# Conditioned time-mix attention with decay, Laplacian step and routed eight-expert MLP

A Trainium2 kernel in raw Bass, and a series of changes to it. Each change is traced through the code, then its result is given.

The kernel runs eight batches through one software pipeline: in the body of b, the engines work on attention of batch b, on the last chunk's normalisation, the output product and the residual of batch b - 1, and on the Laplacian step and router of batch b - 2. TensorE writes eight PSUM banks (LOW and HIGH), ScalarE evacuates and activates, VectorE mixes, masks, normalises and routes, GpSimd multiplies the gate into zt and scatters rows, and the sync engine issues most loads and stores. Many SBUF tensors share bytes: xw is overlaid by mix_hi and mix_lo, lv and lq are parts of att, and the experts' tensors are allocated over the closed attention memory. Only counting semaphores order the engines; `Step.at(per, k)` turns a batch and a position in it into the value to wait for. A second phase then loads the scattered rows of two experts at a time, multiplies them by split weights and adds the gated results into the output.

## The inputs

The reference program's inputs, by name, type and shape:

~~~text
x: float32 [8, 512, 512]
itok_B_0_30: int32 [8]
condB_zX: float32 [8]
condB_zY: float32 [8]
condB_zR: float32 [8]
L0_cond_weights: float32 [32, 512, 512]
L0_attn_time_maa_k: float32 [1, 1, 512]
L0_attn_time_maa_v: float32 [1, 1, 512]
L0_attn_time_maa_r: float32 [1, 1, 512]
L0_attn_time_maa_g: float32 [1, 1, 512]
L0_attn_time_decay: float32 [16, 1]
L0_attn_time_faaaa: float32 [16, 1]
L0_attn_Wr: float32 [512, 512]
L0_attn_Wk: float32 [512, 512]
L0_attn_Wv: float32 [512, 512]
L0_attn_Wg: float32 [512, 512]
L0_attn_Wo: float32 [512, 512]
L0_attn_ln_w: float32 [512]
L0_attn_ln_b: float32 [512]
L0_ffn_Wr: float32 [512, 8]
L0_ffn_br: float32 [8]
L0_ffn_W1: float32 [8, 512, 512]
L0_ffn_b1: float32 [8, 512]
L0_ffn_W2: float32 [8, 512, 512]
L0_ffn_b2: float32 [8, 512]
~~~

## The kernel

This version passes the check below. Parts that the changes do not touch are left out, as marked.

~~~python
from contextlib import ExitStack
import numpy as np
import concourse.bass as bass
from concourse import mybir
F32 = mybir.dt.float32
F32R = mybir.dt.float32r
I32 = mybir.dt.int32
ACT = mybir.ActivationFunctionType
ALU = mybir.AluOpType
AX = mybir.AxisListType
P = 128
B, T, D = 8, 512, 512
KT = D // P
H, N = 16, 32
G = P // N
E = 8
CAP = B * T // E
EW = D + 4
META_GATE, META_TOKEN = D, D + 1
TRASH_ROWS = 2 * CAP
GN_EPS = 1e-5 * 64
HUGE_RATE = 1e30
PV_, PK_, PR_, PG_ = range(4)
RING = 4
C_ID, C_TRI, C_BLK, C_LAG, C_GT, C_Q = (128 * i for i in range(6))
C_TAIL = 6 * 128
C_PRI = C_TAIL + 1
C_EOFF = C_PRI + E
C_TOK = C_EOFF + E
C_TRASH = C_TOK + KT
CW = C_TRASH + 2 * KT
# ... lines 32 to 43 left out
    def __init__(self, reg, off):
        self.reg, self.off = reg, off
    def __sub__(self, k):
        return Step(self.reg, self.off - k)
    def __add__(self, k):
        return Step(self.reg, self.off + k)
    def at(self, per, k):
        return self.reg * per + (self.off * per + k)
    def exists(self):
        return not isinstance(self.reg, int) or 0 <= self.reg + self.off < B
    def index(self):
        return self.reg + self.off
def wait(eng, sem, value):
    if isinstance(value, int) and value <= 0:
        return
    eng.wait_ge(sem, value)
def build(nc, x, subj, zxyr, wcond, maa, wproj, wo, decay_heads, decay_rows, bonus, ln_wb, router_w,
          router_b, w1, b1, w2, b2, consts, out):
    slots = nc.dram_tensor("slots", (2 * B * T, EW), F32).ap()
    ctx, attention_memory, experts_memory = ExitStack(), ExitStack(), ExitStack()
    with ctx:
        def sb(name, shape, dt=F32):
            return ctx.enter_context(nc.sbuf_tensor(name, shape, dt))
        def sb_a(name, shape, dt=F32):
            return attention_memory.enter_context(nc.sbuf_tensor(name, shape, dt))
        def sb_e(name, shape, dt=F32):
            return experts_memory.enter_context(nc.sbuf_tensor(name, shape, dt))
        def sem(name):
            return ctx.enter_context(nc.semaphore(name))
# ... lines 73 to 102 left out
        with ExitStack() as overlaid:
            xw = overlaid.enter_context(nc.sbuf_tensor("xw", [P, 2, KT, T], F32))
        mix_hi = sb_a("mix_hi", [P, RING, T], F32R)
        mix_lo = sb_a("mix_lo", [P, RING, T], F32R)
        hs = sb_a("hs", [P, KT, T + 1])
        kr = sb_a("kr", [P, 2, KT, T])
        v_sb = sb_a("v_sb", [P, KT, D])
        decay = sb_a("decay", [P, KT, G, P])
        att = sb_a("att", [P, KT, G * P])
        rbd = sb_a("rbd", [P, KT, G, P])
        rdec = sb_a("rdec", [P, 2, KT, P])
        kdec = sb_a("kdec", [P, D])
        state = sb_a("state", [P, 2, KT, P])
        st_new = kdec
        st_old = sb_a("st_old", [P, D])
# ... lines 118 to 124 left out
        lv, lq = att[:, 0:2, :], att[:, 2:4, :]
        lh = rdec[:].rearrange("p c g q -> p c (g q)")
        dut = lh
        p_raw = (att[:], zt[:], x1h[:, 0:KT, :], kr[:, 1, :, :])
        attention_memory.close()
        w_raw = sb_e("w_raw", [P, 2, 2, KT, D])
        w_hi = sb_e("w_hi", [P, 2, 2, KT, D], F32R)
        sb_e("under_wo_sb", [P, KT, D])
        rows_sb = sb_e("rows_sb", [P, 2, KT * EW])
        w_lo = sb_e("w_lo", [P, 2, 2, KT, D], F32R)
        xt_hi = sb_e("xt_hi", [P, KT, CAP], F32R)
        xt_lo = sb_e("xt_lo", [P, KT, CAP], F32R)
        ht = sb_e("ht", [P, KT, CAP])
        ht_hi = sb_e("ht_hi", [P, KT, CAP], F32R)
        ht_lo = sb_e("ht_lo", [P, KT, CAP], F32R)
# ... lines 140 to 142 left out
        bank = [ctx.enter_context(nc.psum_tensor(f"bank{i}", [P, 512], F32)) for i in range(8)]
        LOW, HIGH = bank[:4], bank[4:]
# ... lines 145 to 193 left out
        NR = 31
# ... lines 195 to 218 left out
        N_ZERO = 16 * (E + 2)
        N_TAB = 2 + 2 * H + 3
        n_cst, n_cst2 = 6 * 16, 5 * 16
        def used_wait(eng, b, p, tt):
            if tt < KT - 1:
                wait(eng, s_used, b.at(12, 3 * p + tt + 1))
            else:
                wait(eng, s_proj, b.at(16, 4 * p + 4))
        def after_attention(eng, b):
            if b.exists():
                eng.wait_ge(s_pv, b.at(16, 16))
        def attention_bodies(eng, body):
            for b in range(2):
                body(Step(0, b))
            with eng.Fori(0, B - 3) as i:
                body(Step(i, 2))
            for b in range(B - 1, B + 2):
                body(Step(0, b))
        def load_weights(sp, t, e):
            n = t.index() * 2 + e
            sp.dma_start(w_raw[:, e, 0, :, :],
                         w1[bass.ds(n, 1)].rearrange("a (k p) f -> p (a k) f", p=P)).then_inc(s_we[e], 16)
            sp.dma_start(w_raw[:, e, 1, :, :],
                         w2[bass.ds(n, 1)].rearrange("a (k p) f -> p (a k) f", p=P)).then_inc(s_we[e], 16)
        def load_rows(sp, t, e):
            n = t.index() * 2 + e
            sp.dma_start(rows_sb[:, e, :],
                         slots[bass.ds(n * CAP, CAP)].rearrange("(p r) c -> p (r c)", r=KT)).then_inc(s_ein[e], 16)
            sp.dma_start(b2_sb[:, e, :], b2[bass.ds(n, 1)].to_broadcast([P, D])).then_inc(s_ein[e], 16)
        @block.sync
        def _(sp):
            sp.dma_start(subj_sb[:], subj).then_inc(s_subj, 16)
            sp.dma_start(cst[:], consts).then_inc(s_cst, 16)
            sp.dma_start(rate_h[:, 1, :], decay_heads.to_broadcast([P, H])).then_inc(s_cst, 16)
            sp.dma_start(rate_p[:, 1, :], decay_rows).then_inc(s_cst, 16)
            sp.dma_start(bonus_sb[:], bonus.to_broadcast([P, H])).then_inc(s_cst, 16)
            sp.dma_start(maa_sb[:], maa).then_inc(s_cst, 16)
            sp.dma_start(zs[:], zxyr.to_broadcast([P, 3, B])).then_inc(s_cst, 16)
            sp.wait_ge(s_subj, 16)
            def load_xw(b):
                s = sp.value_load(subj_sb[0:1, bass.ds(b.index(), 1)], min_val=0, max_val=wcond.shape[0] - 1)
                xs = x[bass.ds(b.index(), 1)].rearrange("a (p r) t -> (a p) r t", r=KT)
                ws = wcond[bass.ds(s, 1)].rearrange("a (p r) t -> (a p) r t", r=KT)
                for r in range(KT):
                    if (b - 1).exists():
                        used_wait(sp, b - 1, PG_, r)
                    sp.dma_start(xw[:, 0, r, :], xs[:, r, :]).then_inc(s_xw, 16)
                    sp.dma_start(xw[:, 1, r, :], ws[:, r, :]).then_inc(s_xw, 16)
            load_xw(Step(0, 0))
            sp.dma_start(lnwb[:], ln_wb).then_inc(s_cst2, 16)
            sp.dma_start(rw_sb[:], router_w.rearrange("(k p) e -> p k e", p=P)).then_inc(s_cst2, 16)
            sp.dma_start(rb_sb[:], router_b.to_broadcast([P, E])).then_inc(s_cst2, 16)
            sp.dma_start(b1_sb[:], b1).then_inc(s_cst2, 16)
            sp.dma_start(trash[:], consts[:, C_TOK:C_TOK + KT]).then_inc(s_cst2, 16)
            for p in range(5):
                src = wproj[p] if p < 4 else wo
                dst = p_raw[p] if p < 4 else wo_sb[:]
                sp.dma_start(dst, src.rearrange("(k p) o -> p k o", p=P)).then_inc(s_wp[p], 16)
            sp.wait_ge(s_plo, PR_ + 1)
            def body(b):
                if (b - 1).exists():
                    wait(sp, s_lap, (b - 2).at(20, 20))
                    wait(sp, s_lv, (b - 2).at(4, 4))
                    wait(sp, s_lq, (b - 2).at(4, 4))
                    wait(sp, s_store, (b - 2).at(16, 16))
                    sp.dma_start(x1h[:, 1:KT + 1, :],
                                 x[bass.ds((b - 1).index(), 1)].rearrange("a (p r) t -> (a p) r t", r=KT)
                                 ).then_inc(s_resid, 16)
                    sp.wait_ge(s_x1, (b - 1).at(4, 4))
                    sp.dma_start(out[bass.ds((b - 1).index() * T, T)].rearrange("(p r) t -> p r t", r=KT),
                                 x1h[:, 1:KT + 1, :]).then_inc(s_store, 16)
                    for lo, hi in ((1, 113), (113, P)):
                        sp.dma_start(x1h[lo:hi, 0, :], x1h[lo - 1:hi - 1, KT, :]).then_inc(s_halo, 16)
                    for lo, hi in ((0, 112), (112, P - 1)):
                        sp.dma_start(x1h[lo:hi, KT + 1, :], x1h[lo + 1:hi + 1, 1, :]).then_inc(s_halo, 16)
                    sp.dma_start(x1h[0:1, 0, :], x1h[0:1, 2, :]).then_inc(s_halo, 16)
                    sp.dma_start(x1h[P - 1:P, KT + 1, :], x1h[P - 1:P, KT - 1, :]).then_inc(s_halo, 16)
                if b.exists() and (b + 1).exists():
                    load_xw(b + 1)
# ... lines 298 to 321 left out
        def _(pe):
            def split_product(dst, lhs_hi, lhs_lo, rhs_hi, rhs_lo, start, stop):
                pe.matmul(dst, lhs_hi, rhs_hi, start=start, stop=False)
                pe.matmul(dst, lhs_hi, rhs_lo, start=False, stop=False)
                return pe.matmul(dst, lhs_lo, rhs_hi, start=False, stop=stop)
            def cond_tile(b, m, dst):
                if m == 0:
                    pe.wait_ge(s_xw, b.at(128, 128))
                for r in range(KT):
                    last = pe.matmul(dst[:], xw[:, 0, r, m * P:(m + 1) * P], xw[:, 1, r, :], start=r == 0, stop=r == KT - 1)
                last.then_inc(s_cond, 1)
            def project(b, p, banks, free):
                pe.wait_ge(s_plo, p + 1)
                for tt in range(KT):
                    pe.wait_ge(s_mix, b.at(16, 4 * p + tt + 1))
                    j = (4 * p + tt) % RING
                    for m in range(KT):
# ... lines 339 to 350 left out
            def output_product(b):
                pe.wait_ge(s_wp[4], 16)
                pe.wait_ge(s_z, b.at(4, 4))
                for r in range(KT):
                    nxt = b + 1
                    if nxt.exists():
                        pe.wait_ge(s_pev, nxt.at(16, 4 * PR_ + r + 1))
                    else:
                        wait(pe, s_sd, b.at(4, 4))
                        wait(pe, s_st, b.at(5, 5))
                    for k in range(KT):
                        last = pe.matmul(LOW[r][:], zt[:, k, r * P:(r + 1) * P], wo_sb[:, k, :],
                                         start=k == 0, stop=k == KT - 1)
                    last.then_inc(s_o, 1)
            def logits(b):
                for k in range(KT):
                    if (b + 2).exists():
                        wait(pe, s_pev, (b + 2).at(16, 4 * PG_ + k + 1))
                    elif (b + 1).exists():
                        pe.wait_ge(s_mask, (b + 1).at(16, 16))
# ... lines 371 to 389 left out
            def prefix(b):
                pe.wait_ge(s_rt, b.at(NR, 8))
                if (b + 1).exists():
                    pe.wait_ge(s_x1, (b + 1).at(4, 2))
                pe.matmul(LOW[1][:, 0:E], tri, cnt[:], start=True, stop=False, skip_group_check=True)
                pe.matmul(LOW[1][:, E:2 * E], ones[:], cnt[:], start=False, stop=True,
                          skip_group_check=True).then_inc(s_pre, 1)
            def scores(b, c):
                for g in range(KT):
# ... lines 399 to 402 left out
                    else:
                        pe.wait_ge(s_pev, b.at(16, 4 * PG_ + g + 1))
                    if g == 0:
                        pe.wait_ge(s_rbd, b.at(16, 4 * c + 4))
                    pe.matmul(HIGH[g][:], kr[:, 0, g, c * P:(c + 1) * P],
                              rbd[:, g, :, :].rearrange("p i q -> p (i q)"), start=True,
                              stop=True).then_inc(s_sc, 1)
            def bank_of_state(b, c):
                if c > 0:
                    wait(pe, s_st, b.at(5, (1, 2)[c - 1]))
                elif (b - 1).exists():
                    pe.wait_ge(s_x1, (b - 1).at(4, 3))
                else:
                    pe.wait_ge(s_pev, b.at(16, 4 * PR_ + 3))
            def k_transpose(b, c):
                bank_of_state(b, c)
                for g in range(KT):
                    last = pe.transpose(LOW[2][:, g * P:(g + 1) * P], kr[:, 0, g, c * P:(c + 1) * P], ident)
                last.then_inc(s_ktr, 1)
            def state_product(b, c):
                pe.wait_ge(s_kdec, b.at(3, c + 1))
                for g in range(KT):
                    last = pe.matmul(LOW[2][:, g * P:(g + 1) * P], kdec[:, g * P:(g + 1) * P],
                                     v_sb[:, c, g * P:(g + 1) * P], start=True, stop=True)
                last.then_inc(s_kv, 1)
            def bank_of_y(b, c):
                if c >= 2:
                    pe.wait_ge(s_sd, b.at(4, c - 1))
                elif (b - 2).exists():
                    pe.wait_ge(s_rt, (b - 2).at(NR, 1 if c == 0 else 12))
                elif (b - 1).exists():
                    pe.wait_ge(s_x1, (b - 1).at(4, c + 1))
                else:
                    pe.wait_ge(s_pev, b.at(16, 4 * PR_ + c + 1))
            def from_state(b, c):
                bank_of_y(b, c)
                pe.wait_ge(s_st, b.at(5, (1, 3, 5)[c - 1]))
                pe.wait_ge(s_rdec, b.at(3, c))
                for g in range(KT):
                    last = pe.matmul(LOW[c % 2][:, g * P:(g + 1) * P], state[:, c % 2, g, :], rdec[:, c % 2, g, :],
                                     start=g == 0, stop=False, skip_group_check=True)
                last.then_inc(s_inter, 1)
# ... lines 445 to 455 left out
            def variance(b, c):
                pe.wait_ge(s_sq, b.at(8, 2 * c + 2))
                pe.matmul(LOW[c % 2][:], blk_mean[:], sq[:], start=True, stop=True).then_inc(s_var, 1)
            def cond_bank(b, m):
                if m > 0:
                    pe.wait_ge(s_hev, (b + 1).at(4, m))
                elif (b - 1).exists():
                    pe.wait_ge(s_x1, (b - 1).at(4, 4))
                else:
                    pe.wait_ge(s_pev, b.at(16, 4 * PR_ + 4))
            def body(b):
                if b.exists():
                    def free_v(m):
                        wait(pe, s_mask, b.at(16, 0))
                    def free_k(m):
                        if not (b - 1).exists():
                            if m == 0:
                                pe.wait_ge(s_hev, 4)
                        elif m < 2:
                            pe.wait_ge(s_sd, (b - 1).at(4, m + 3))
                        elif m == 2:
                            pe.wait_ge(s_st, (b - 1).at(5, 5))
                        else:
                            pe.wait_ge(s_hev, b.at(4, 4))
                    def free_r(m):
                        pe.wait_ge(s_pev, b.at(16, 4 * PK_ + m + 1))
                    def free_g(m):
                        pe.wait_ge(s_pev, b.at(16, m + 1))
                    project(b, PV_, HIGH, free_v)
                if (b - 1).exists():
                    variance(b - 1, KT - 1)
                if b.exists():
                    project(b, PK_, LOW, free_k)
                    project(b, PR_, LOW, free_r)
                if (b - 1).exists():
                    output_product(b - 1)
                if b.exists():
                    project(b, PG_, HIGH, free_g)
                if (b - 2).exists():
                    logits(b - 2)
                if not b.exists():
                    if (b - 2).exists():
                        prefix(b - 2)
                    return
                for c in range(KT):
                    if c == KT - 1 and (b + 1).exists():
                        cond_bank(b, c)
                        cond_tile(b + 1, c, LOW[3])
                    scores(b, c)
                    if c < KT - 1:
                        k_transpose(b, c)
                    if c > 0:
                        from_scores(b, c - 1)
                    elif (b - 2).exists():
                        prefix(b - 2)
                    if c < KT - 1 and (b + 1).exists():
                        cond_bank(b, c)
                        cond_tile(b + 1, c, LOW[3])
                    if c > 0:
                        variance(b, c - 1)
                    if c < KT - 1:
                        state_product(b, c)
                    if c > 0:
                        from_state(b, c)
                from_scores(b, KT - 1)
            for m in range(KT):
                if m == 0:
                    pe.wait_ge(s_cst, n_cst)
                    pe.wait_ge(s_init, 2)
                cond_tile(Step(0, 0), m, LOW[m])
            attention_bodies(pe, body)
# ... lines 527 to 576 left out
        def _(act):
# ... lines 578 to 589 left out
            def h_evac(b, m, src):
                if m == 0:
                    wait(act, s_mix, (b - 1).at(16, 16))
                act.wait_ge(s_cond, b.at(4, m + 1))
                act.activation(hs[:, m, 1:T + 1], src[:], ACT.Copy).then_inc(s_hev, 1)
            def w_high(t, e, w):
                if w == 0:
                    act.wait_ge(s_we[e], t.at(32, 32))
                act.activation(w_hi[:, e, w, :, :], w_raw[:, e, w, :, :], ACT.Copy).then_inc(s_whi, 1)
            def mix_high(b, t):
                j = t - RING
                if t == 0:
                    act.wait_ge(s_cond, b.at(4, 4))
                used_wait(act, b if j >= 0 else b - 1, (j % 16) // 4, j % 4)
                act.wait_ge(s_mixed, b.at(16, t + 1))
                act.activation(mix_hi[:, t % RING, :], mixed[t % 2][:], ACT.Copy).then_inc(s_mhi, 1)
            def p_high(p):
                if p == PV_:
                    act.wait_ge(s_wv, 3)
                else:
                    act.wait_ge(s_wp[p], 16)
                act.activation(p_hi[:, p, :, :], p_raw[p], ACT.Copy).then_inc(s_phi, 1)
            p_high(PV_)
            act.wait_ge(s_init, 2)
# ... lines 614 to 619 left out
            def proj_evac(b, p, banks):
                for m in range(KT):
                    act.wait_ge(s_proj, b.at(16, 4 * p + m + 1))
                    if m == 0:
                        if p == PV_:
                            wait(act, s_pv, b.at(16, 0))
                        if p == PR_:
                            wait(act, s_rbd, b.at(16, 0))
                            act.wait_ge(s_plo, PG_ + 1)
                        if p == PG_:
                            wait(act, s_o, b.at(4, 0))
                    if p == PG_:
                        act.activation(zt[:, m, :].rearrange("p (r q) -> p r q", r=KT),
                                       banks[m][:].rearrange("p (q r) -> p r q", r=KT), ACT.Gelu).then_inc(s_pev, 1)
                    else:
                        o = v_sb[:, m, :] if p == PV_ else kr[:, p - PK_, m, :]
                        act.activation(o, banks[m][:], ACT.Copy).then_inc(s_pev, 1)
            def lap_factor(b, r):
                if r == 0:
                    act.wait_ge(s_x1, b.at(4, 4))
                    after_attention(act, b + 1)
                if r >= 2:
                    act.wait_ge(s_lap, b.at(20, 5 * (r - 2) + 5))
                act.sem_inc(s_act_on, 1)
                act.wait_ge(s_tab, N_TAB)
                act.activation(lq[:, r % 2, :], x1h[:, r + 1, :], ACT.Identity, bias=zq[:, 1, bass.ds(b.index(), 1)],
                               scale=zq[:, 0, bass.ds(b.index(), 1)]).then_inc(s_lq, 1)
            def du_evac(b):
                for k in range(KT):
                    act.wait_ge(s_dtr, b.at(4, k + 1))
                    if k >= 2:
                        act.wait_ge(s_log, b.at(4, k - 1))
                    act.activation(dut[:, k % 2, :], HIGH[k][:], ACT.Copy).then_inc(s_dev, 1)
            def body(b):
                now, before, last = b.exists(), (b - 1).exists(), (b - 2).exists()
                if last:
                    lap_factor(b - 2, 0)
                    lap_factor(b - 2, 1)
                if now:
                    mix_high(b, 4)
                    mix_high(b, 5)
                    proj_evac(b, PV_, HIGH)
                if before:
                    deviation(b - 1, KT - 1)
                if not now and before:
                    act.wait_ge(s_pv, 16 * B)
                    for e in range(2):
                        for w in range(2):
                            w_high(Step(0, 0), e, w)
                if now:
                    mix_high(b, 6)
                if before:
                    affine(b - 1, KT - 1)
                if now:
                    mix_high(b, 7)
                if last:
                    lap_factor(b - 2, 2)
                if now:
                    mix_high(b, 8)
                    proj_evac(b, PK_, LOW)
                    mix_high(b, 9)
                if last:
                    lap_factor(b - 2, 3)
                if now:
                    mix_high(b, 10)
                    mix_high(b, 11)
                    proj_evac(b, PR_, LOW)
                    for t in range(12, 16):
                        mix_high(b, t)
                    proj_evac(b, PG_, HIGH)
                if (b - 2).exists():
                    du_evac(b - 2)
                    act.wait_ge(s_rt, (b - 2).at(NR, 3))
                    act.activation(lg[:, 2, :, :], lg[:, 1, :, :], ACT.Exp).then_inc(s_rex, 1)
                if b.exists():
                    for c in range(KT):
                        if c == KT - 1 and (b + 1).exists():
                            h_evac(b + 1, c, LOW[3])
                            mix_high(b + 1, 0)
                        if c > 0:
                            squares(b, c - 1)
                        if c < KT - 1 and (b + 1).exists():
                            h_evac(b + 1, c, LOW[3])
                        if c == KT - 1 and (b + 1).exists():
                            mix_high(b + 1, 1)
                        if c > 0:
                            deviation(b, c - 1)
                            affine(b, c - 1)
                    if (b + 1).exists():
                        mix_high(b + 1, 2)
                        mix_high(b + 1, 3)
                    squares(b, KT - 1)
            def squares(b, c):
                act.wait_ge(s_pv, b.at(16, 4 * c + 4))
                if c >= 2:
                    act.wait_ge(s_z, b.at(4, c - 1))
                else:
                    wait(act, s_z, b.at(4, c - 2 + 1))
                act.activation(yc[:, c % 2, :], LOW[c % 2][:], ACT.Copy).then_inc(s_sq, 1)
                wait(act, s_nrm, b.at(8, 2 * c))
                act.activation(sq[:], LOW[c % 2][:], ACT.Square).then_inc(s_sq, 1)
            def deviation(b, c):
                act.wait_ge(s_var, b.at(4, c + 1))
                act.activation(sq[:], LOW[c % 2][:], ACT.Sqrt, bias=eps[:]).then_inc(s_sd, 1)
            def affine(b, c):
                act.wait_ge(s_nrm, b.at(8, 2 * c + 2))
                for g in range(KT):
                    y = yc[:, c % 2, g * P:(g + 1) * P]
                    act.activation(y, y, ACT.Identity, bias=lnwb[:, 1, g:g + 1], scale=lnwb[:, 0, g:g + 1]).then_inc(s_aff, 1)
            attention_bodies(act, body)
            def e_evac(t, e):
                for k in range(KT):
                    act.wait_ge(s_etr, t.at(8, 4 * e + k + 1))
                    act.activation(xt_hi[:, k, :], LOW[k][:], ACT.Copy).then_inc(s_xhi, 1)
            def e_relu(t, e, first):
                for m in range(KT):
# ... lines 736 to 762 left out
        def _(dve):
            dve.memset(hs[:, :, 0:1], 0.0).then_inc(s_init, 1)
            dve.memset(ones[:], 1.0).then_inc(s_init, 1)
            dve.memset(base[:], 1.0).then_inc(s_init, 1)
            dve.memset(du[:], 0.0).then_inc(s_init, 1)
            dve.memset(eps[:], GN_EPS).then_inc(s_init, 1)
            dve.memset(rbd[:], 0.0).then_inc(s_init, 1)
            dve.wait_ge(s_cst, n_cst)
            dve.tensor_scalar(blk_mean[:], blk, 1.0 / N, None, ALU.mult).then_inc(s_init, 1)
# ... lines 772 to 784 left out
            dve.tensor_tensor(zq[:, 1, :], zs[:, 0, :], zs[:, 1, :], ALU.add).then_inc(s_tab, 1)
            dve.wait_ge(s_tab, n_tab + 2)
            dve.scalar_tensor_tensor(zq[:, 1, :], zq[:, 1, :], -2.0, zs[:, 2, :], ALU.mult, ALU.add).then_inc(s_tab, 1)
            def mixed_tile(b, t):
                p, tt = t // 4, t % 4
                m = mixed[t % 2][:]
                if p == PV_:
                    dve.wait_ge(s_hev, b.at(4, tt + 1))
                dve.tensor_tensor(m, hs[:, tt, 0:T], hs[:, tt, 1:T + 1], ALU.subtract).then_inc(s_diff, 1)
                dve.wait_ge(s_diff, b.at(16, t + 1))
                dve.scalar_tensor_tensor(m, m, maa_sb[:, p, tt:tt + 1], hs[:, tt, 1:T + 1],
                                         ALU.mult, ALU.add).then_inc(s_mixed, 1)
            def mixed_low(b, t):
                dve.wait_ge(s_mhi, b.at(16, t + 1))
                dve.tensor_tensor(mix_lo[:, t % RING, :], mixed[t % 2][:], mix_hi[:, t % RING, :].bitcast(F32),
                                  ALU.subtract).then_inc(s_mix, 1)
            def p_low(p):
                dve.wait_ge(s_phi, p + 1)
                dve.tensor_tensor(p_lo[:, p, :, :], p_raw[p], p_hi[:, p, :, :].bitcast(F32),
                                  ALU.subtract).then_inc(s_plo, 1)
            def laplacian(b, r):
                y = x1h[:, r + 1, :]
                s = b.index()
# ... lines 808 to 820 left out
            def residual(b):
                dve.wait_ge(s_resid, b.at(16, 16))
                for r in range(KT):
                    dve.wait_ge(s_o, b.at(4, r + 1))
                    dve.tensor_tensor(x1h[:, r + 1, :], LOW[r][:], x1h[:, r + 1, :], ALU.add).then_inc(s_x1, 1)
            def bc_e(v):
                return v.unsqueeze(2).to_broadcast([P, KT, E])
            def bc_r(v):
                return v.unsqueeze(1).to_broadcast([P, KT, E])
            def router(b, part):
                n = [8 * part]
                def step(ins):
                    n[0] += 1
                    ins.then_inc(s_rt, 1)
                    return n[0]
                def after(k):
                    dve.wait_ge(s_rt, b.at(NR, k))
                L, S_, X_, EQ, CA, MK, PO, W_ = (lg[:, i, :, :] for i in range(8))
# ... lines 839 to 890 left out
                after(25)
                step(dve.tensor_scalar(trash[:], trash[:], float(T), None, ALU.add))
                step(dve.tensor_copy(du[:, :, META_GATE], gate))
                for r in range(KT):
                    step(dve.tensor_scalar(du[:, r, 0:D], du[:, r, 0:D], gate[:, r:r + 1], None, ALU.mult))
                assert n[0] == NR
            def r_spread(b, c):
                dve.wait_ge(s_pev, b.at(16, 12))
                wait(dve, s_sc, b.at(16, 4 * c))
                for i in range(G):
                    hp = slice(i * N, (i + 1) * N)
                    dve.tensor_copy(rbd[hp, :, i, :], kr[hp, 1, :, c * P:(c + 1) * P]).then_inc(s_rbd, 1)
            def mask(b, c, i):
                dve.wait_ge(s_sc, b.at(16, 4 * c + i + 1))
                if c > 0:
                    dve.wait_ge(s_pv, b.at(16, 4 * (c - 1) + i + 1))
                else:
                    wait(dve, s_pv, b.at(16, i - 3))
                dve.tensor_tensor(att[:, i, :], HIGH[i][:], decay[:, i, :, :].rearrange("p h q -> p (h q)"),
                                  ALU.mult).then_inc(s_mask, 1)
            def k_decay(b, c):
                dve.wait_ge(s_ktr, b.at(3, c + 1))
                wait(dve, s_kv, b.at(3, c))
                dve.tensor_tensor(kdec[:].rearrange("p (h n) -> p h n", n=N), LOW[2][:].rearrange("p (h n) -> p h n", n=N),
                                  kpow[:].unsqueeze(2).to_broadcast([P, H, N]), ALU.mult).then_inc(s_kdec, 1)
            def state_step(b, c):
                dve.wait_ge(s_kv, b.at(3, c + 1))
                new = st_new[:] if c else state[:, 1, :, :].rearrange("p g q -> p (g q)")
                if c == 0:
                    wait(dve, s_inter, b.at(3, 0))
                    wait(dve, s_wst, b.at(2, 0))
                dve.tensor_tensor(new.rearrange("p (g q) -> p g q", g=KT), LOW[2][:].rearrange("p (g q) -> p g q", g=KT),
                                  blk.unsqueeze(1).to_broadcast([P, KT, P]), ALU.mult).then_inc(s_st, 1)
                if c:
                    dve.wait_ge(s_st, b.at(5, 2 * c))
                    dve.wait_ge(s_wst, b.at(2, c))
                    dst = state[:, (c + 1) % 2, :, :].rearrange("p g q -> p (g q)")
                    dve.tensor_tensor(dst, st_new[:], st_old[:], ALU.add).then_inc(s_st, 1)
            def w_low(t, e, w):
                dve.wait_ge(s_whi, t.at(4, 2 * e + w + 1))
                dve.tensor_tensor(w_lo[:, e, w, :, :], w_raw[:, e, w, :, :], w_hi[:, e, w, :, :].bitcast(F32),
                                  ALU.subtract).then_inc(s_wlo, 1)
            def divide(b, c):
                dve.wait_ge(s_sd, b.at(4, c + 1))
                dve.reciprocal(sq[:], sq[:]).then_inc(s_nrm, 1)
                dve.wait_ge(s_nrm, b.at(8, 2 * c + 1))
                dve.tensor_tensor(yc[:, c % 2, :], yc[:, c % 2, :], sq[:], ALU.mult).then_inc(s_nrm, 1)
            def body(b):
                now, before, last = b.exists(), (b - 1).exists(), (b - 2).exists()
                if last:
                    dve.wait_ge(s_halo, (b - 2).at(96, 96))
                    dve.wait_ge(s_scat, (b - 2).at(64, N_ZERO))
                for t in range(4, 16):
                    if now:
                        mixed_tile(b, t)
                    if last and t in (4, 5, 9, 11):
                        laplacian(b - 2, (4, 5, 9, 11).index(t))
                    if t == 7 and before:
                        divide(b - 1, KT - 1)
                    if now:
                        mixed_low(b, t)
                if now:
                    r_spread(b, 0)
                if before:
                    residual(b - 1)
                if last:
                    router(b - 2, 0)
                if not now and before:
                    for e in range(2):
                        for w in range(2):
                            w_low(Step(0, 0), e, w)
                if not now:
                    router(b - 2, 1)
                    return
                for c in range(KT):
                    v_mix = c == KT - 1 and (b + 1).exists()
                    if v_mix:
                        mixed_tile(b + 1, 0)
                    for i in range(G):
                        mask(b, c, i)
                        if i == 0 and c < KT - 1:
                            k_decay(b, c)
                        if i == 1 and v_mix:
                            mixed_low(b + 1, 0)
                    if c < KT - 1:
                        r_spread(b, c + 1)
                        state_step(b, c)
                    if v_mix:
                        mixed_tile(b + 1, 1)
                    if c > 0:
                        divide(b, c - 1)
                    if c == 0 and last:
                        router(b - 2, 1)
                    if v_mix:
                        mixed_low(b + 1, 1)
                        for t in (2, 3):
                            mixed_tile(b + 1, t)
                            mixed_low(b + 1, t)
            dve.wait_ge(s_cst2, n_cst2)
            wv = p_raw[PV_].rearrange("p k (h n) -> p k h n", n=N)
            dve.wait_ge(s_wp[PV_], 16)
            dve.tensor_reduce(vmean[:], wv, AX.X, ALU.add).then_inc(s_wv, 1)
            dve.wait_ge(s_wv, 1)
            dve.tensor_scalar(vmean[:], vmean[:], 1.0 / N, None, ALU.mult).then_inc(s_wv, 1)
            dve.wait_ge(s_wv, 2)
            dve.tensor_tensor(wv, wv, vmean[:].unsqueeze(3).to_broadcast([P, KT, H, N]), ALU.subtract).then_inc(s_wv, 1)
            p_low(PV_)
            for t in range(KT):
# ... lines 999 to 1003 left out
            def tokens(t, e):
                rows = rows_sb[:, e, :].rearrange("p (r c) -> p r c", r=KT)
                dve.wait_ge(s_ein[e], t.at(32, 32))
                wait(dve, s_add[e], t.at(64, 0))
                dve.tensor_scalar(tok_f[:, e, :], rows[:, :, META_TOKEN], 0.0, None, ALU.is_equal).then_inc(s_tok, 1)
                dve.wait_ge(s_tok, t.at(8, 4 * e + 1))
# ... lines 1010 to 1015 left out
            def x_low(t, e):
                for k in range(KT):
                    dve.wait_ge(s_xhi, t.at(8, 4 * e + k + 1))
                    dve.tensor_tensor(xt_lo[:, k, :], LOW[k][:], xt_hi[:, k, :].bitcast(F32),
                                      ALU.subtract).then_inc(s_xlo, 1)
            def hidden_low(t, e):
                for m in range(KT):
                    dve.wait_ge(s_relu, t.at(16, 8 * e + 2 * m + 2))
                    dve.tensor_tensor(ht_lo[:, m, :], ht[:, m, :], ht_hi[:, m, :].bitcast(F32),
                                      ALU.subtract).then_inc(s_hlo, 1)
            def results(t, e):
                for r in range(KT):
                    dve.wait_ge(s_down, t.at(8, 4 * e + r + 1))
                    dve.tensor_tensor(res[:, e, r, :], HIGH[r][:], b2_sb[:, e, :], ALU.add).then_inc(s_b2, 1)
                for r in range(KT):
                    dve.wait_ge(s_b2, t.at(8, 4 * e + r + 1))
                    dve.tensor_scalar(res[:, e, r, :], res[:, e, r, :], gate_e[:, e, r:r + 1], None,
                                      ALU.mult).then_inc(s_gate, 1)
# ... lines 1034 to 1048 left out
            with dve.Fori(0, E // 2 - 2) as i:
                pair(Step(i, 1), False)
            pair(Step(0, E // 2 - 1), True)
        @block.gpsimd
        def _(pool):
            pool.wait_ge(s_init, 6)
            for e in range(E):
                pool.dma_start(slots[e * CAP:(e + 1) * CAP].rearrange("(p r) c -> p r c", r=KT), du[:]).then_inc(s_scat, 16)
            for e in range(2):
                at = B * T + e * CAP
                pool.dma_start(out[at:at + CAP].rearrange("(p r) c -> p r c", r=KT), du[:, :, 0:D]).then_inc(s_scat, 16)
            pool.wait_ge(s_cst2, n_cst2)
            pool.wait_ge(s_exp, 2 + H + 1 + KT + 1)
            def vertical(b, r):
                pool.wait_ge(s_halo, b.at(96, 96))
                if r == 0:
                    after_attention(pool, b + 1)
                if r >= 2:
                    pool.wait_ge(s_lap, b.at(20, 5 * (r - 2) + 5))
                pool.tensor_tensor(lv[:, r % 2, :], x1h[:, r, :], x1h[:, r + 2, :], ALU.add).then_inc(s_lv, 1)
            def r_decay(b, c):
                pool.wait_ge(s_pev, b.at(16, 12))
                if c == 1 and (b - 2).exists():
                    pool.wait_ge(s_log, (b - 2).at(4, 4))
                if c >= 3:
                    pool.wait_ge(s_inter, b.at(3, c - 2))
                else:
                    wait(pool, s_inter, b.at(3, 0))
                pool.tensor_tensor(rdec[:, c % 2, :, :], kr[:, 1, :, c * P:(c + 1) * P], rpow[:], ALU.mult).then_inc(s_rdec, 1)
            def state_decay(b, c):
                pool.wait_ge(s_st, b.at(5, 2 * c - 1))
                pool.tensor_tensor(st_old[:].rearrange("p (g q) -> p g q", g=KT), state[:, c % 2, :, :],
                                   wpow[:].unsqueeze(2).to_broadcast([P, KT, P]), ALU.mult).then_inc(s_wst, 1)
            def z_product(b, c):
                pool.wait_ge(s_aff, b.at(16, 4 * c + 4))
                pool.wait_ge(s_pev, b.at(16, 16))
                q = P // KT
                z = zt[:].rearrange("p g (r q) -> p g r q", r=KT)[:, :, :, c * q:(c + 1) * q]
                pool.tensor_tensor(z, yc[:, c % 2, :].rearrange("p (g q r) -> p g r q", g=KT, r=KT), z,
                                   ALU.mult).then_inc(s_z, 1)
            def scatter(b):
                pool.wait_ge(s_rt, b.at(NR, NR))
                pool.sem_inc(s_pool_on, 1)
                pool.wait_ge(s_scat, N_ZERO)
                for r in range(KT):
                    pool.indirect_dma_start(slots, bass.IndirectOffsetOnAxis(slot_i[:, r:r + 1], 0),
                                            du[:, r, :], None).then_inc(s_scat, 16)
            def body(b):
                for r in range(KT):
                    if (b - 2).exists():
                        vertical(b - 2, r)
                    if r == 1 and (b - 1).exists():
                        z_product(b - 1, KT - 1)
                if b.exists():
                    r_decay(b, 1)
                    r_decay(b, 2)
                if (b - 2).exists():
                    scatter(b - 2)
                if b.exists():
                    state_decay(b, 1)
                    z_product(b, 0)
                    r_decay(b, 3)
                    state_decay(b, 2)
                    for c in range(1, KT - 1):
                        z_product(b, c)
            attention_bodies(pool, body)
            def add_rows(t, e):
                pool.wait_ge(s_tok, t.at(8, 4 * e + 4))
                for r in range(KT):
                    pool.wait_ge(s_gate, t.at(8, 4 * e + r + 1))
                    pool.sem_inc(s_pool_on, 1)
                    pool.wait_ge(s_store, 16 * B)
                    pool.indirect_dma_start(out, bass.IndirectOffsetOnAxis(tok_i[:, e, r:r + 1], 0),
                                            res[:, e, r, :], None, compute_op=ALU.add).then_inc(s_add[e], 16)
# ... lines 1123 to 1127 left out
def kernel(x, itok_B_0_30, condB_zX, condB_zY, condB_zR, L0_cond_weights, L0_attn_time_maa_k, L0_attn_time_maa_v,
# ... lines 1129 to 1133 left out
    def channels(a):
        return np.asarray(a).reshape(KT, P).T
# ... lines 1136 to 1159 left out
    args = [nc.dram_tensor(k, a.shape, mybir.dt.from_np(a.dtype), kind="ExternalInput").ap()
            for k, a in arrays.items()]
    out = nc.dram_tensor("out_rows", (B * T + TRASH_ROWS, D), F32, kind="ExternalOutput").ap()
# ... lines 1163 to 1166 left out
~~~

## The check

Each version is built for the chip and then run in the instruction-level simulator with its race detector on. The run must end, and the outputs must be finite and agree with the reference within bounds. A version can fail by a data race (a PSUM bank conflict among them), a semaphore race, a deadlock, NaN or inf, wrong values, a read of memory that it has not written, or a refusal by the build. The simulator fills memory that was never written with NaN and refuses most reads of bytes that still belong to an earlier tile.

## Change 1, to the kernel above

~~~diff
--- before.py
+++ after.py
@@ -1059,6 +1059,16 @@
                 pool.dma_start(out[at:at + CAP].rearrange("(p r) c -> p r c", r=KT), du[:, :, 0:D]).then_inc(s_scat, 16)
             pool.wait_ge(s_cst2, n_cst2)
             pool.wait_ge(s_exp, 2 + H + 1 + KT + 1)
+            def difference(b, t):
+                if t < KT:
+                    pool.wait_ge(s_hev, b.at(4, t + 1))
+                    if t == 0 and (b - 1).exists():
+                        pool.wait_ge(s_st, (b - 1).at(5, 5))
+                if t >= 2:
+                    pool.wait_ge(s_mix, b.at(16, t - 1))
+                elif (b - 1).exists():
+                    pool.wait_ge(s_mix, b.at(16, t - 1))
+                pool.tensor_tensor(mixed[t % 2][:], hs[:, t % 4, 0:T], hs[:, t % 4, 1:T + 1], ALU.subtract).then_inc(s_diff, 1)
             def vertical(b, r):
                 pool.wait_ge(s_halo, b.at(96, 96))
                 if r == 0:
@@ -1094,23 +1104,49 @@
                     pool.indirect_dma_start(slots, bass.IndirectOffsetOnAxis(slot_i[:, r:r + 1], 0),
                                             du[:, r, :], None).then_inc(s_scat, 16)
             def body(b):
-                for r in range(KT):
-                    if (b - 2).exists():
-                        vertical(b - 2, r)
-                    if r == 1 and (b - 1).exists():
-                        z_product(b - 1, KT - 1)
-                if b.exists():
+                now, before, last = b.exists(), (b - 1).exists(), (b - 2).exists()
+                if now:
+                    difference(b, 4)
+                if last:
+                    vertical(b - 2, 0)
+                    vertical(b - 2, 1)
+                if now:
+                    difference(b, 5)
+                    difference(b, 6)
+                if before:
+                    z_product(b - 1, KT - 1)
+                if now:
+                    difference(b, 7)
+                    difference(b, 8)
+                if last:
+                    vertical(b - 2, 2)
+                if now:
+                    difference(b, 9)
+                    difference(b, 10)
+                if last:
+                    vertical(b - 2, 3)
+                if now:
+                    for t in range(11, 16):
+                        difference(b, t)
                     r_decay(b, 1)
                     r_decay(b, 2)
-                if (b - 2).exists():
+                if last:
                     scatter(b - 2)
-                if b.exists():
+                if now:
                     state_decay(b, 1)
                     z_product(b, 0)
                     r_decay(b, 3)
                     state_decay(b, 2)
-                    for c in range(1, KT - 1):
-                        z_product(b, c)
+                    z_product(b, 1)
+                    if (b + 1).exists():
+                        difference(b + 1, 0)
+                        difference(b + 1, 1)
+                    z_product(b, 2)
+                    if (b + 1).exists():
+                        difference(b + 1, 2)
+                        difference(b + 1, 3)
+            for t in range(KT):
+                difference(Step(0, 0), t)
             attention_bodies(pool, body)
             def add_rows(t, e):
                 pool.wait_ge(s_tok, t.at(8, 4 * e + 4))
~~~

The change adds a function difference on GpSimd, which subtracts neighbouring columns of hs into mixed and increments s_diff, and interleaves its calls with that engine's other work. Two things are to be checked: whether each s_diff wait in mixed_tile stands for the subtraction of its own tile, and whether every write of mixed[t % 2] is ordered against its other writers and its readers.

mixed_tile keeps its own subtraction, `dve.tensor_tensor(m, hs[:, tt, 0:T], hs[:, tt, 1:T + 1], ALU.subtract).then_inc(s_diff, 1)`, and difference increments s_diff for the same tile. A tile now adds two, a batch 32, while `dve.wait_ge(s_diff, b.at(16, t + 1))` counts one per tile. At tile 0 the value 1 is supplied by either engine alone, so the wait does not cover both writes.

For tile 0 of batch 0, `difference(Step(0, 0), 0)` waits for s_hev at 1; t is below 2 and no batch precedes, so it has no s_mix wait. GpSimd's earlier waits, s_init, s_cst2 and s_exp, concern setup. VectorE's subtraction of that tile also waits for s_hev at 1. Both are released by the same increment, and neither waits for the other. From t = 2 the s_mix wait covers only mixed_low two tiles back.

Two unordered writes of mixed[0] race. A chip is harmed as well: a late GpSimd write puts the bare difference over the tile that `scalar_tensor_tensor` has already mixed.

Verdict: it fails with a data race.

Result: the version failed with a data race.

~~~text
RaceCondition: Single-core race (core 0)
WRITE(kdec) without proper synchronization with prior op WRITE(kdec) which is DVE instruction #49, but this WRITE is only synchronized with DVE instructions through #47.
Prior Instruction I-4546 : DVE TensorTensor wait:S[s_hev]>=1 out=[dt.float32@kdec_set:[[512, 128], [1, 512]]] in=[dt.float32@hs_set:[[2052, 128], [1, 512]], dt.float32@hs_set+1:[[2052, 128], [1, 512]]] op=AluOpType.subtract  update:S[s_diff]++1
Current Instruction I-6282 :  PL TensorTensor wait:S[s_hev]>=1 out=[dt.float32@kdec_set:[[512, 128], [1, 512]]] in=[dt.float32@hs_set:[[2052, 128], [1, 512]], dt.float32@hs_set+1:[[2052, 128], [1, 512]]] op=AluOpType.subtract  update:S[s_diff]++1
~~~

## Change 2, to the kernel above

~~~diff
--- before.py
+++ after.py
@@ -1109,7 +1109,7 @@
                     z_product(b, 0)
                     r_decay(b, 3)
                     state_decay(b, 2)
-                    for c in range(1, KT - 1):
+                    for c in range(1, KT):
                         z_product(b, c)
             attention_bodies(pool, body)
             def add_rows(t, e):
~~~

The change extends the last loop of the GpSimd body, so that z_product(b, KT - 1) is also called there. Two things are to be checked: whether the s_aff wait of that call can be met before GpSimd goes on to the next body's vertical calls, and whether zt is multiplied once per column group with s_z rising by four per batch.

z_product(b, 3) waits for s_aff at 16b + 16, hence for affine(b, 3), which needs divide(b, 3) at t == 7 of VectorE's body b + 1. For b = 0, body 1 has neither vertical nor laplacian, so the wait is met while GpSimd stands in body 0. For b = 1 the new call stands ahead of vertical(0, 0), and laplacian(0, 0), which uses that lv, stands ahead of divide(1, 3). That circle is a second fault, reached only after body 1 has begun.

Body 1 still calls `z_product(b - 1, KT - 1)` at r == 1. Columns 96 to 127 of each group of zt are multiplied twice for batch 0, and s_z rises by five. At the repeat, s_aff and s_pev at 16 are already met, and no GpSimd line waits for the s_z of the first call. The Trainium skill, "GPSIMD Engine Reference", states that completion does not hold back the next Pool instruction. The second read of zt thus races with the first write, before the circle is reached. On a chip the double product is wrong too.

Verdict: it fails with a data race.

Result: the version failed with a data race.

~~~text
RaceCondition: Single-core race (core 0)
READ(zt) without proper synchronization with prior op WRITE(zt) which is Pool instruction #24, but this READ is only synchronized with Pool instructions through #22.
Prior Instruction I-6303 :  PL TensorTensor wait:S[s_pev]>=16 out=[dt.float32@zt_set+96:[[2048, 128], [128, 16], [1, 32]]] in=[dt.float32@yc_set+512:[[1024, 128], [128, 4], [1, 4], [4, 32]], dt.float32@zt_set+96:[[2048, 128], [128, 16], [1, 32]]] op=AluOpType.mult  update:S[s_z]++1
Current Instruction I-6306 :  PL TensorTensor wait:S[s_pev]>=16 out=[dt.float32@zt_set+96:[[2048, 128], [128, 16], [1, 32]]] in=[dt.float32@yc_set+512:[[1024, 128], [128, 4], [1, 4], [4, 32]], dt.float32@zt_set+96:[[2048, 128], [128, 16], [1, 32]]] op=AluOpType.mult  update:S[s_z]++1
~~~

## Change 3, to the kernel above

~~~diff
--- before.py
+++ after.py
@@ -722,7 +722,7 @@
                 act.wait_ge(s_var, b.at(4, c + 1))
                 act.activation(sq[:], LOW[c % 2][:], ACT.Sqrt, bias=eps[:]).then_inc(s_sd, 1)
             def affine(b, c):
-                act.wait_ge(s_nrm, b.at(8, 2 * c + 2))
+                act.wait_ge(s_nrm, b.at(4, c + 1))
                 for g in range(KT):
                     y = yc[:, c % 2, g * P:(g + 1) * P]
                     act.activation(y, y, ACT.Identity, bias=lnwb[:, 1, g:g + 1], scale=lnwb[:, 0, g:g + 1]).then_inc(s_aff, 1)
~~~

The change makes affine wait for s_nrm at b.at(4, c + 1) where it waited at b.at(8, 2 * c + 2). Two things are to be checked: whether s_nrm at the new value shows that divide(b, c) has written its product to yc, and whether in later batches affine is ordered behind divide, by this wait or by another.

divide increments s_nrm twice per chunk: its reciprocal brings the count to 8b + 2c + 1, its product into yc to 8b + 2c + 2. The new value is 4b + c + 1. For b = 0 and c = 0 that is 1, the count of the reciprocal alone. affine(0, 0) may therefore run `act.activation(y, y, ACT.Identity, ...)` on yc[:, 0] while `dve.tensor_tensor(yc[:, c % 2, :], yc[:, c % 2, :], sq[:], ALU.mult)` is still to write it.

In batch 1, chunk 0 waits for 5, although squares(1, 0) has already waited for 8; the wait demands nothing of divide(1, 0). On ACT, deviation(b, c) precedes affine(b, c), but its s_sd starts divide and does not follow it. squares of chunk c + 1 does wait for divide(b, c), yet it is issued behind affine(b, c). For c = 3, mix_high(b + 1, 6) lies between, and VectorE mixes that tile before t == 7, where divide stands.

Nothing orders the read of yc behind the product, so the first affine races. A chip could also scale unnormalised values, or lose one of the two writes.

Verdict: it fails with a data race.

Result: the version failed with a data race.

~~~text
RaceCondition: Single-core race (core 0)
READ(yc) without proper synchronization with prior op WRITE(yc) which is DVE instruction #126, but this READ is only synchronized with DVE instructions through #125.
Prior Instruction I-4687 : DVE TensorTensor wait:S[s_nrm]>=1 out=[dt.float32@yc_set:[[1024, 128], [1, 512]]] in=[dt.float32@yc_set:[[1024, 128], [1, 512]], dt.float32@sq_set:[[512, 128], [1, 512]]] op=AluOpType.mult  update:S[s_nrm]++1
Current Instruction I-3458 : ACT Activation wait:S[s_nrm]>=1 out=[dt.float32@yc_set:[[1024, 128], [1, 128]]] in=[dt.float32@yc_set:[[1024, 128], [1, 128]], dt.float32@lnwb_set+4:[[8, 128], [1, 1]], dt.float32@lnwb_set:[[8, 128], [1, 1]], 0] func=ActivationFunctionType.Identity  update:S[s_aff]++1
~~~

## Change 4, to the kernel above

~~~diff
--- before.py
+++ after.py
@@ -356,7 +356,7 @@
                     if nxt.exists():
                         pe.wait_ge(s_pev, nxt.at(16, 4 * PR_ + r + 1))
                     else:
-                        wait(pe, s_sd, b.at(4, 4))
+                        wait(pe, s_nrm, b.at(8, 8))
                         wait(pe, s_st, b.at(5, 5))
                     for k in range(KT):
                         last = pe.matmul(LOW[r][:], zt[:, k, r * P:(r + 1) * P], wo_sb[:, k, :],
~~~

The change makes output_product of the last batch wait for s_nrm at b.at(8, 8) where it waited for s_sd at b.at(4, 4). Two things are to be checked: whether that s_nrm value implies that deviation has finished reading LOW[0] and LOW[1], and whether divide(b, KT - 1) can reach it without anything that output_product has yet to produce.

deviation increments s_sd once per chunk, four per batch, in the instruction that reads LOW[c % 2]: LOW[0] last at c = 2, LOW[1] at c = 3. divide increments s_nrm twice per chunk behind `dve.wait_ge(s_sd, b.at(4, c + 1))`. The changed branch runs only for b = 7, where the value is 7 * 8 + 8 = 64. That takes all 64 increments, divide(7, 3) included, and so s_sd at 32, which takes all 32 deviations. Both banks have been read. The s_st wait for LOW[2] is untouched.

divide(7, 3) stands at t == 7 of VectorE's body 8. It needs deviation(7, 3), hence variance(7, 3), which TensorE issues in that body ahead of output_product(7). Ahead of divide stand laplacian calls for batch 6, whose residual used output_product(6) from body 7. residual(7), the reader of the new s_o, comes after the loop. Moreover `pe.wait_ge(s_z, b.at(4, 4))` precedes: s_z at 32 needs z_product(7, 3), which needs affine(7, 3), which waits for s_nrm at 64. The new wait is met on arrival.

Verdict: it passes the check.

Result: the version passed the check.

## Change 5, to the kernel above

~~~diff
--- before.py
+++ after.py
@@ -248,6 +248,8 @@
         @block.sync
         def _(sp):
             sp.dma_start(subj_sb[:], subj).then_inc(s_subj, 16)
+            for r in range(KT):
+                sp.dma_start(xw[:, 0, r, :], x[0].rearrange("(p r) t -> p r t", r=KT)[:, r, :]).then_inc(s_xw, 16)
             sp.dma_start(cst[:], consts).then_inc(s_cst, 16)
             sp.dma_start(rate_h[:, 1, :], decay_heads.to_broadcast([P, H])).then_inc(s_cst, 16)
             sp.dma_start(rate_p[:, 1, :], decay_rows).then_inc(s_cst, 16)
@@ -262,7 +264,7 @@
                 for r in range(KT):
                     if (b - 1).exists():
                         used_wait(sp, b - 1, PG_, r)
-                    sp.dma_start(xw[:, 0, r, :], xs[:, r, :]).then_inc(s_xw, 16)
+                        sp.dma_start(xw[:, 0, r, :], xs[:, r, :]).then_inc(s_xw, 16)
                     sp.dma_start(xw[:, 1, r, :], ws[:, r, :]).then_inc(s_xw, 16)
             load_xw(Step(0, 0))
             sp.dma_start(lnwb[:], ln_wb).then_inc(s_cst2, 16)
~~~

The change issues the x rows of the first batch right after the load of subj_sb, and leaves load_xw to load x rows only for later batches. Two things are to be checked: whether s_xw reaches b.at(128, 128) only once all eight row loads of batch b have landed, and whether the early loads fill xw[:, 0] with the layout that cond_tile expects.

Four early loads of `x[0]` add 4 * 16 to s_xw. In `load_xw(Step(0, 0))` the test `(b - 1).exists()` is false, so only the four loads of xw[:, 1] follow: 64 + 64 = 128 for batch 0. Every later call is `load_xw(b + 1)` under `b.exists()`, so the test is true and eight loads add 128. Before the loads of batch b + 1 are issued, 128(b + 1) increments exist in all, and the wait at b.at(128, 128) needs each of them. Later loads cannot fill in: used_wait holds them for tiles consumed by project(b, PG_), which TensorE issues behind the cond_tile(b, 0) that has made this wait.

The early source puts row 4p + r of batch 0 on partition p of xw[:, 0, r, :]. load_xw's `"a (p r) t -> (a p) r t"` gives the same rows for index 0, and the wcond rows use the same split, so cond_tile contracts matching rows. These loads need no subj_sb value. mix_high, which writes the overlaid bytes, waits at t == 0 for s_cond at 4, after the four tiles of cond_tile.

Verdict: it passes the check.

Result: the version passed the check.
